# A change to a kernel

A Trainium2 kernel in raw Bass. Each change is traced through the code before it is run; then its result is given, and at the end why.

## The inputs

From the reference program:

~~~python
kernel_name = 'mk_xattn_seq_d1_seqx_r2_13e2b8'
_drawn_inputs = setup_inputs
def setup_inputs(seed: int=0):
    np.random.seed(seed)
    _w = jnp.asarray
    def _rec_inputs():
        import jax
        import jax.numpy as jnp
        _rk = jax.random.key(seed)
        x = -0.0002928 + 1 * jax.random.normal(jax.random.fold_in(_rk, 1), (8, 1024, 512), jnp.float32)
        _lenS = 1024 - jax.random.randint(jax.random.fold_in(_rk, 7), (8,), 0, max(1, 1024 // 4) + 1, jnp.int32)
        _lenS2 = 64 - jax.random.randint(jax.random.fold_in(_rk, 8), (8,), 0, max(1, 64 // 4) + 1, jnp.int32)
        _ctx_1024P = jax.random.normal(jax.random.fold_in(_rk, 11), (8, 16, 512), jnp.float32)
        _ctx_1024c = jax.random.dirichlet(jax.random.fold_in(_rk, 511), 0.3 * jnp.ones((16,), jnp.float32), (8, 64))
        _ctx_1024t = jnp.einsum('bsk,bkd->bsd', _ctx_1024c, _ctx_1024P)
        _ctx_1024t = _ctx_1024t * jax.lax.rsqrt(jnp.mean(jnp.square(_ctx_1024t)) + 1e-12) * 0.953939
        ctx_1024 = -1.39393e-06 + 0.999914 * (_ctx_1024t + 0.3 * jax.random.normal(jax.random.fold_in(_rk, 611), (8, 64, 512), jnp.float32))
        return (x, ctx_1024)
    x, ctx_1024 = _rec_inputs()
    def _L0_xattn_setup():
        import jax, jax.numpy as jnp
        import numpy as np
        D_MODEL = 512
        NUM_HEADS = 16
        D_K = D_MODEL // NUM_HEADS
        LN_EPS = 1e-05
        key = jax.random.key(seed)
        ks = jax.random.split(key, 9)
        B, S = (2, 1024)
        scale = 1.0 / np.sqrt(D_MODEL)
        return {'query': jax.random.normal(ks[0], (B, S, D_MODEL), jnp.float32), 'key': jax.random.normal(ks[1], (B, S, D_MODEL), jnp.float32), 'value': jax.random.normal(ks[2], (B, S, D_MODEL), jnp.float32), 'w_q': jax.random.normal(ks[3], (D_MODEL, D_MODEL), jnp.float32) * scale, 'w_k': jax.random.normal(ks[4], (D_MODEL, D_MODEL), jnp.float32) * scale, 'w_v': jax.random.normal(ks[5], (D_MODEL, D_MODEL), jnp.float32) * scale, 'w_o': jax.random.normal(ks[6], (D_MODEL, D_MODEL), jnp.float32) * scale, 'b_o': jnp.zeros((D_MODEL,), jnp.float32), 'ln_gamma': jnp.ones((D_MODEL,), jnp.float32), 'ln_beta': jnp.zeros((D_MODEL,), jnp.float32)}
    _L0_xattn_all = _L0_xattn_setup()
    _L0_xattn_in = {k: v for k, v in _L0_xattn_all.items() if k in ('w_q', 'w_k', 'w_v', 'w_o', 'b_o', 'ln_gamma', 'ln_beta')}
    del _L0_xattn_all
    return {'x': x, 'ctx_1024': ctx_1024, 'L0_xattn_w_q': _L0_xattn_in['w_q'], 'L0_xattn_w_k': _L0_xattn_in['w_k'], 'L0_xattn_w_v': _L0_xattn_in['w_v'], 'L0_xattn_w_o': _L0_xattn_in['w_o'], 'L0_xattn_b_o': _L0_xattn_in['b_o'], 'L0_xattn_ln_gamma': _L0_xattn_in['ln_gamma'], 'L0_xattn_ln_beta': _L0_xattn_in['ln_beta']}
def setup_inputs(seed=0):
    import zlib
    import numpy as np
    out = dict(_drawn_inputs(seed))
    spreads = {'L0_xattn_b_o': (0.0, 0.1),
     'L0_xattn_ln_gamma': (1.0, 0.2),
     'L0_xattn_ln_beta': (0.0, 0.1)}
    factors = {}
    for name, (base, spread) in spreads.items():
        noise = np.random.default_rng([zlib.crc32(name.encode()), seed]).standard_normal(out[name].shape)
        drawn = base * np.exp(spread * noise) if base else spread * noise
        out[name] = jnp.asarray(drawn.astype(out[name].dtype))
    for name, factor in factors.items():
        out[name] = (out[name] * factor).astype(out[name].dtype)
    return out
~~~

## The kernel

This version passes the check below.

~~~python
from collections import namedtuple
from contextlib import ExitStack
import concourse.bass as bass
from concourse import mybir
Step = namedtuple("Step", "c odd batch split stage1 stage2 output next_keys next_values")
def cross_attention_kernel(nc, xT, x, ctxT, wqT, wkT, wvT, woT, b_o, gamma, beta, out):
    fp32, fp32r = mybir.dt.float32, mybir.dt.float32r
    ALU, ACT, AX = mybir.AluOpType, mybir.ActivationFunctionType, mybir.AxisListType
    P = 128
    DM, ROWS = xT.shape
    CTX_ROWS = ctxT.shape[1]
    BATCHES, HEADS = 8, 16
    KEYS = CTX_ROWS // BATCHES
    DK = DM // HEADS
    KT = DM // P
    CHUNK = 512
    CHUNKS = ROWS // CHUNK
    G = KT
    HG = HEADS // G
    PAIRS = HG // 2
    TH = G * HG
    TILES = CHUNKS * G
    LAST = 4
    SCALE = float(DK) ** -0.5
    EPS = 1e-5
    assert CHUNKS == 2 * BATCHES and G == CHUNK // P and 2 * KEYS == P and KT * P == DM
    def step_of(c, odd, batch, whole=False):
        if whole:
            return Step(c, odd, batch, True, True, True, True, not odd, odd)
        return Step(c, odd, batch, 0 <= c + 2 < CHUNKS, 0 <= c + 1 < CHUNKS, 0 <= c < CHUNKS,
                    0 <= c - 1 < CHUNKS, not odd and 0 <= batch + 1 < BATCHES, odd and 0 <= batch < BATCHES)
    def all_slots(slot):
        def quarters(eng_step, before):
            for g in range(G):
                slot(eng_step, g, before if g == 0 else eng_step, (g - 1) % G)
        return quarters
    def all_steps(eng, slot):
        quarters = all_slots(slot)
        def fixed(c):
            return step_of(c, c % 2, (c + 1) // 2)
        for c in range(-2, 3):
            quarters(fixed(c), fixed(c - 1))
        with eng.Fori(1, BATCHES - 2) as i:
            even, odd = step_of(2 * i, 0, i, whole=True), step_of(2 * i + 1, 1, i + 1, whole=True)
            quarters(odd, even)
            quarters(step_of(2 * i + 2, 0, i + 1, whole=True), odd)
        for c in range(CHUNKS - 3, CHUNKS + 1):
            quarters(fixed(c), fixed(c - 1))
        slot(fixed(CHUNKS + 1), 0, fixed(CHUNKS), G - 1)
    def last_tile(st, g):
        return isinstance(st.c, int) and 4 * (st.c - 1) + g >= TILES - LAST
    def wait(eng, sem, value):
        if not isinstance(value, int) or value > 0:
            eng.wait_ge(sem, value)
    xT_v = xT.rearrange("(k p) n -> k p n", p=P)
    ctxT_v, wqT_v, wkT_v, wvT_v, woT_v = (
        a.rearrange("(k p) n -> k p n", p=P) for a in (ctxT, wqT, wkT, wvT, woT))
    with ExitStack() as ctx:
        def sb(name, shape, dt, stack=ctx):
            return stack.enter_context(nc.sbuf_tensor(name, shape, dt))
        def sem(name):
            return ctx.enter_context(nc.semaphore(name))
        wq_hi, wq_lo = sb("wq_hi", [P, KT, DM], fp32r), sb("wq_lo", [P, KT, DM], fp32r)
        wo_hi, wo_lo = sb("wo_hi", [P, KT, DM], fp32r), sb("wo_lo", [P, KT, DM], fp32r)
        keys_hi, keys_lo = sb("keys_hi", [P, G, CTX_ROWS], fp32r), sb("keys_lo", [P, G, CTX_ROWS], fp32r)
        values = sb("values", [P, BATCHES, HEADS // 2, DK], fp32)
        kbd_hi, kbd_lo = sb("kbd_hi", [P, G, HG * KEYS], fp32r), sb("kbd_lo", [P, G, HG * KEYS], fp32r)
        vbd_hi, vbd_lo = sb("vbd_hi", [P, G, PAIRS * P], fp32r), sb("vbd_lo", [P, G, PAIRS * P], fp32r)
        bias_row, gamma_row, beta_row = (sb(n, [P, DM], fp32) for n in ("bias_row", "gamma_row", "beta_row"))
        ident = sb("ident", [P, P], fp32)
        minus_half = sb("minus_half", [P, 1], fp32)
        xT_raw = sb("xT_raw", [P, KT, CHUNK], fp32)
        x_hi, x_lo = sb("x_hi", [P, 2, KT, CHUNK], fp32r), sb("x_lo", [P, 2, KT, CHUNK], fp32r)
        q_hi, q_lo = sb("q_hi", [P, 2, CHUNK], fp32r), sb("q_lo", [P, 2, CHUNK], fp32r)
        shifted = sb("shifted", [P, TH, KEYS], fp32)
        row_max, row_sum, row_inv = (sb(n, [P, TH], fp32) for n in ("row_max", "row_sum", "row_inv"))
        pT_hi, pT_lo = sb("pT_hi", [P, PAIRS, CHUNK], fp32r), sb("pT_lo", [P, PAIRS, CHUNK], fp32r)
        x_raw = sb("x_raw", [P, 2, DM], fp32)
        stats = sb("stats", [P, 2, 6], fp32)
        mean_var = sb("mean_var", [P, 2, 2], fp32)
        neg_mean, var_eps, rstd, shift = (sb(n, [P, 2], fp32) for n in ("neg_mean", "var_eps", "rstd", "shift"))
        with ExitStack() as first:
            wk_raw, wq_raw, ctx_raw, wv_raw, wo_raw = (
                sb(n, [P, KT, DM], fp32, first) for n in ("wk_raw", "wq_raw", "ctx_raw", "wv_raw", "wo_raw"))
        c_hi, c_lo = [None, None], [None, None]
        for odd in range(2):
            c_hi[odd] = sb(f"c_hi{odd}", [P, G, CHUNK], fp32r)
            c_lo[odd] = sb(f"c_lo{odd}", [P, G, CHUNK], fp32r)
        z = sb("z", [P, 2, DM], fp32)
        y = sb("y", [P, 2, DM], fp32)
        probs = sb("probs", [P, G, G, HG * KEYS], fp32)
        def ps(name, banks):
            return ctx.enter_context(nc.psum_tensor(name, [P, banks, 512], fp32))
        ps_q, ps_s, ps_t, ps_c, ps_o = ps("ps_q", 2), ps("ps_s", 2), ps("ps_t", 2), ps("ps_c", 1), ps("ps_o", 1)
        ps_k = [ps_q[:, 0, :], ps_q[:, 1, :], ps_s[:, 0, :], ps_s[:, 1, :]]
        ps_v = [ps_t[:, 0, :], ps_t[:, 1, :], ps_o[:, 0, :], ps_o[:, 0, :]]
        def output_bank(c, g):
            return ps_q[:, 0, :] if isinstance(c, int) and c >= CHUNKS - 1 and g % 2 else ps_o[:, 0, :]
        ctx_loaded, wk_loaded, wv_loaded, wq_loaded, wo_loaded = (
            [sem(f"{n}_loaded{k}") for k in range(KT)] for n in ("ctx", "wk", "wv", "wq", "wo"))
        rows_loaded = sem("rows_loaded")
        xT_loaded = [sem(f"xT_loaded{k}") for k in range(KT)]
        x_loaded = [sem(f"x_loaded{s}") for s in range(2)]
        y_stored = [sem(f"y_stored{s}") for s in range(2)]
        blocks_zeroed, ident_zeroed, ident_done = sem("blocks_zeroed"), sem("ident_zeroed"), sem("ident_done")
        keys_product, keys_hi_done, keys_lo_done = sem("keys_product"), sem("keys_hi_done"), sem("keys_lo_done")
        values_product, values_done = sem("values_product"), sem("values_done")
        wq_hi_done, wq_lo_done, wo_hi_done, wo_lo_done = (
            sem(n) for n in ("wq_hi_done", "wq_lo_done", "wo_hi_done", "wo_lo_done"))
        x_hi_done, x_lo_done = sem("x_hi_done"), sem("x_lo_done")
        q_product, q_hi_done, q_lo_done = sem("q_product"), sem("q_hi_done"), sem("q_lo_done")
        kbd_done, vbd_hi_done, vbd_lo_done = sem("kbd_done"), sem("vbd_hi_done"), sem("vbd_lo_done")
        scores_done, max_done, shifted_done, exp_done = (
            sem(n) for n in ("scores_done", "max_done", "shifted_done", "exp_done"))
        sum_done, inv_done, probs_done = sem("sum_done"), sem("inv_done"), sem("probs_done")
        pT_done, pT_hi_done, pT_lo_done = sem("pT_done"), sem("pT_hi_done"), sem("pT_lo_done")
        c_product, c_hi_done, c_lo_done = sem("c_product"), sem("c_hi_done"), sem("c_lo_done")
        o_product, biased_done, z_done = sem("o_product"), sem("biased_done"), sem("z_done")
        stats_done, mean_var_done, moments_done = sem("stats_done"), sem("mean_var_done"), sem("moments_done")
        rstd_done, shift_done, normed_done, scaled_done, y_done = (
            sem(n) for n in ("rstd_done", "shift_done", "normed_done", "scaled_done", "y_done"))
        last_scaled_done, last_y_done = sem("last_scaled_done"), sem("last_y_done")
        def value_blocks(t, half, g):
            return t[64 * half:64 * half + 64, g, :].rearrange("p (x c) -> p x c", c=64)[
                :, 0:4:3, DK * half:DK * half + DK]
        block = ctx.enter_context(nc.Block())
        @block.sync
        def _(sp):
            for k in range(KT):
                sp.dma_start(ctx_raw[:, k, :], ctxT_v[k, :, :]).then_inc(ctx_loaded[k], 16)
            for k in range(KT):
                sp.dma_start(xT_raw[:, k, :], xT_v[k, :, 0:CHUNK]).then_inc(xT_loaded[k], 16)
            for k in range(KT):
                sp.dma_start(wv_raw[:, k, :], wvT_v[k, :, :]).then_inc(wv_loaded[k], 16)
            for row, src in ((bias_row, b_o), (gamma_row, gamma), (beta_row, beta)):
                sp.dma_start(row[:, :], src.partition_broadcast(P)).then_inc(rows_loaded, 16)
            for s in range(2):
                sp.dma_start(x_raw[:, s, :], x[s * P:(s + 1) * P, :]).then_inc(x_loaded[s], 16)
            for k in range(KT):
                sp.dma_start(wo_raw[:, k, :], woT_v[k, :, :]).then_inc(wo_loaded[k], 16)
            def slot(st, g, before, gb):
                c = st.c
                tile = 4 * (c - 1) + g
                if (st.output or before.output) and (not isinstance(c, int) or 1 < tile < TILES - LAST + 2):
                    wait(sp, y_done, tile - 1)
                    sp.dma_start(out[bass.ds(P * (tile - 2), P), :], y[:, g % 2, :]).then_inc(y_stored[g % 2], 16)
                if st.output and (not isinstance(c, int) or tile + 2 < TILES):
                    wait(sp, biased_done, tile + 1)
                    sp.dma_start(x_raw[:, g % 2, :], x[bass.ds(P * (tile + 2), P), :]
                                 ).then_inc(x_loaded[g % 2], 16)
                if st.split and (not isinstance(c, int) or c + 3 < CHUNKS):
                    wait(sp, x_lo_done, 4 * (c + 2) + g + 1)
                    sp.dma_start(xT_raw[:, g, :], xT_v[g, :, bass.ds(CHUNK * (c + 3), CHUNK)]
                                 ).then_inc(xT_loaded[g], 16)
            all_steps(sp, slot)
            for n in range(LAST):
                sp.wait_ge(last_y_done, n + 1)
                tile = TILES - LAST + n
                sp.dma_start(out[P * tile:P * (tile + 1), :], y[:, tile % 2, :]).then_inc(y_stored[tile % 2], 16)
            for s in range(2):
                sp.wait_ge(y_stored[s], 16 * TILES // 2)
        @block.tensor
        def _(pe):
            for g in range(G):
                for k in range(KT):
                    if g == 0:
                        pe.wait_ge(wk_loaded[k], 16)
                        pe.wait_ge(ctx_loaded[k], 16)
                    mm = nc.tensor.matmul(ps_k[g], wk_raw[:, k, g * P:(g + 1) * P], ctx_raw[:, k, :],
                                          start=(k == 0), stop=(k == KT - 1))
                mm.then_inc(keys_product, 1)
            def project_values(first, count):
                for b2, k in (divmod(n, KT) for n in range(first, first + count)):
                    if b2 == 3 and k == 0:
                        pe.wait_ge(values_done, 3)
                    pe.wait_ge(wv_loaded[k], 16)
                    mm = nc.tensor.matmul(ps_v[b2], ctx_raw[:, k, b2 * P:(b2 + 1) * P], wv_raw[:, k, :],
                                          start=(k == 0), stop=(k == KT - 1))
                    if k == KT - 1:
                        mm.then_inc(values_product, 1)
            def three_passes(dst, pairs, first=True, last=True):
                passes = [p for (l_hi, l_lo), (r_hi, r_lo) in pairs
                          for p in ((l_lo, r_hi), (l_hi, r_lo), (l_hi, r_hi))]
                for n, (lhs, rhs) in enumerate(passes):
                    mm = nc.tensor.matmul(dst, lhs, rhs, start=(first and n == 0),
                                          stop=(last and n == len(passes) - 1))
                return mm
            def slot(st, g, before, gb):
                c = st.c
                if st.stage1:
                    n = 4 * (c + 1) + g
                    par = 1 - st.odd
                    if g == 0:
                        wait(pe, x_lo_done, n + 4)
                        if isinstance(c, int) and c == -1:
                            pe.wait_ge(wq_lo_done, KT)
                    if isinstance(c, int) and c == -1:
                        pe.wait_ge(keys_lo_done, g + 1)
                    wait(pe, q_lo_done, n - 1)
                    three_passes(ps_q[:, g % 2, :], [
                        ((wq_hi[:, k, g * P:(g + 1) * P], wq_lo[:, k, g * P:(g + 1) * P]),
                         (x_hi[:, par, k, :], x_lo[:, par, k, :])) for k in range(KT)]).then_inc(q_product, 1)
                if isinstance(c, int) and c == -1:
                    project_values(2 * g, 2)
                if st.stage2:
                    n = 4 * c + g
                    wait(pe, probs_done, n + 1)
                    wait(pe, pT_lo_done, n)
                    if isinstance(c, int) and c == 0 and g == 0:
                        pe.wait_ge(ident_done, 1)
                        pe.wait_ge(values_done, 2)
                    for pair in range(PAIRS):
                        for t in range(G):
                            mm = nc.tensor.transpose(ps_t[:, pair, t * P:(t + 1) * P],
                                                     probs[:, g, t, pair * P:(pair + 1) * P], ident[:, :])
                    mm.then_inc(pT_done, 1)
                if isinstance(c, int) and c == 0:
                    project_values(8 + 2 * g, 1)
                if st.output:
                    n = 4 * (c - 1) + g
                    par = 1 - st.odd
                    if g == 0:
                        wait(pe, c_lo_done, n + 3)
                        if isinstance(c, int) and c == 1:
                            pe.wait_ge(wo_lo_done, KT)
                    if isinstance(c, int) and c == 1 and g == 0:
                        pe.wait_ge(values_done, 4)
                    if isinstance(c, int) and c >= CHUNKS - 1 and (c, g) != (CHUNKS - 1, 0):
                        pe.wait_ge(z_done, n - 1)
                        pe.wait_ge(q_lo_done, 4 * CHUNKS)
                    else:
                        wait(pe, z_done, n)
                    groups = [((c_hi[par][:, k, g * P:(g + 1) * P], c_lo[par][:, k, g * P:(g + 1) * P]),
                               (wo_hi[:, k, :], wo_lo[:, k, :])) for k in range(KT)]
                    three_passes(output_bank(c, g), groups[:-1], last=False)
                    if g == 0:
                        wait(pe, c_lo_done, n + 4)
                    three_passes(output_bank(c, g), groups[-1:], first=False).then_inc(o_product, 1)
                if st.stage1:
                    n = 4 * (c + 1) + g
                    wait(pe, q_lo_done, n + 1)
                    if st.odd:
                        wait(pe, kbd_done, 4 * st.batch + g + 1)
                    wait(pe, shifted_done, n)
                    for t in range(G):
                        rows = slice(t * P, (t + 1) * P)
                        mm = three_passes(ps_s[:, t // 2, (t % 2) * HG * KEYS:(t % 2 + 1) * HG * KEYS], [
                            ((q_hi[:, g % 2, rows], q_lo[:, g % 2, rows]),
                             (kbd_hi[:, g, :], kbd_lo[:, g, :]))])
                    mm.then_inc(scores_done, 1)
                if isinstance(c, int) and c == 0:
                    project_values(9 + 2 * g, 1)
                if st.stage2:
                    n = 4 * c + g
                    wait(pe, pT_lo_done, n + 1)
                    wait(pe, c_lo_done, n)
                    if not st.odd:
                        wait(pe, vbd_lo_done, 4 * st.batch + g + 1)
                    three_passes(ps_c[:, 0, :], [
                        ((vbd_hi[:, g, pair * P:(pair + 1) * P], vbd_lo[:, g, pair * P:(pair + 1) * P]),
                         (pT_hi[:, pair, :], pT_lo[:, pair, :])) for pair in range(PAIRS)]).then_inc(c_product, 1)
            all_steps(pe, slot)
        @block.scalar
        def _(act):
            def to_hi(dst, src):
                return nc.scalar.activation(dst, src, ACT.Copy)
            for k in range(KT):
                act.dma_start(wk_raw[:, k, :], wkT_v[k, :, :]).then_inc(wk_loaded[k], 16)
            for k in range(KT):
                act.dma_start(wq_raw[:, k, :], wqT_v[k, :, :]).then_inc(wq_loaded[k], 16)
            for k in range(KT):
                act.wait_ge(wq_loaded[k], 16)
                to_hi(wq_hi[:, k, :], wq_raw[:, k, :]).then_inc(wq_hi_done, 1)
            def enter_values(batch, c, g):
                wait(act, c_product, 4 * c + g + 1)
                if isinstance(c, int) and c == -1:
                    act.wait_ge(values_done, 1)
                for half in range(2):
                    src = values[64 * half:64 * half + 64, bass.ds(batch, 1), PAIRS * g:PAIRS * (g + 1), :]
                    last = to_hi(value_blocks(vbd_hi, half, g), src.rearrange("p b r d -> p (b r) d"))
                last.then_inc(vbd_hi_done, 1)
            def slot(st, g, before, gb):
                c, cb = st.c, before.c
                if before.stage2:
                    if gb == 0:
                        wait(act, o_product, 4 * (cb - 1))
                    wait(act, c_product, 4 * cb + gb + 1)
                    to_hi(c_hi[before.odd][:, gb, :], ps_c[:, 0, :]).then_inc(c_hi_done, 1)
                if st.split:
                    wait(act, xT_loaded[g], 16 * (c + 3))
                    if g == 0:
                        wait(act, q_product, 4 * c + 4)
                    to_hi(x_hi[:, st.odd, g, :], xT_raw[:, g, :]).then_inc(x_hi_done, 1)
                if isinstance(c, int) and c == -2:
                    act.wait_ge(keys_product, g + 1)
                    to_hi(keys_hi[:, g, :], ps_k[g]).then_inc(keys_hi_done, 1)
                if st.stage1:
                    n = 4 * (c + 1) + g
                    wait(act, scores_done, n - 1)
                    wait(act, q_product, n + 1)
                    to_hi(q_hi[:, g % 2, :], ps_q[:, g % 2, :]).then_inc(q_hi_done, 1)
                if before.stage1:
                    n = 4 * (cb + 1) + gb
                    wait(act, pT_done, n - 3)
                    wait(act, shifted_done, n + 1)
                    nc.scalar.activation(probs[:, gb, :, :].rearrange("p t (h k) -> p (t h) k", k=KEYS),
                                         shifted[:, :, :], ACT.Exp, scale=SCALE).then_inc(exp_done, 1)
                if st.stage2:
                    wait(act, c_product, 4 * c + g)
                    wait(act, pT_done, 4 * c + g + 1)
                    to_hi(pT_hi[:, :, :], ps_t[:, :, :]).then_inc(pT_hi_done, 1)
                if before.output and not last_tile(before, gb):
                    n = 4 * (cb - 1) + gb
                    s = gb % 2
                    wait(act, shift_done, n + 1)
                    wait(act, y_stored[s], 16 * (2 * (cb - 1) + gb // 2))
                    nc.scalar.activation(y[:, s, :], z[:, s, :], ACT.Identity, bias=shift[:, s:s + 1],
                                         scale=rstd[:, s:s + 1]).then_inc(normed_done, 1)
                if before.next_keys:
                    wait(act, scores_done, 4 * (cb + 1) + gb + 1)
                    if isinstance(cb, int) and cb == -2:
                        act.wait_ge(keys_lo_done, gb + 1)
                        act.wait_ge(blocks_zeroed, 4)
                    for whole, bd in ((keys_hi, kbd_hi), (keys_lo, kbd_lo)):
                        for j in range(HG):
                            rows = slice(DK * j, DK * j + DK)
                            last = to_hi(bd[rows, gb, KEYS * j:KEYS * (j + 1)],
                                         whole[rows, gb, bass.ds(KEYS * (before.batch + 1), KEYS)].bitcast(fp32))
                    last.then_inc(kbd_done, 1)
                if isinstance(c, int) and c in (-1, 0) and g % 2:
                    b2 = 2 * (c + 1) + g // 2
                    act.wait_ge(values_product, b2 + 1)
                    for b in range(2):
                        for half in range(2):
                            src = ps_v[b2][KEYS * b:KEYS * (b + 1), :].rearrange(
                                "p (r h d) -> p r h d", h=2, d=DK)[:, :, half, :]
                            last = nc.scalar.activation(
                                values[64 * half:64 * half + 64, 2 * b2 + b, :, :], src, ACT.Copy)
                    last.then_inc(values_done, 1)
                if before.next_values:
                    enter_values(before.batch, cb, gb)
                if isinstance(c, int) and c == 0:
                    act.wait_ge(wo_loaded[g], 16)
                    to_hi(wo_hi[:, g, :], wo_raw[:, g, :]).then_inc(wo_hi_done, 1)
            all_steps(act, slot)
        @block.vector
        def _(dve):
            def to_lo(dst, whole, hi):
                return nc.vector.tensor_tensor(dst, whole, hi.bitcast(fp32), ALU.subtract)
            scores = ps_s[:, :, :].rearrange("p b (r k) -> p (b r) k", k=KEYS)
            for t in (kbd_hi, kbd_lo, vbd_hi, vbd_lo):
                nc.vector.memset(t[:, :, :].bitcast(fp32), 0.0).then_inc(blocks_zeroed, 1)
            for k in range(KT):
                dve.wait_ge(wq_hi_done, k + 1)
                to_lo(wq_lo[:, k, :], wq_raw[:, k, :], wq_hi[:, k, :]).then_inc(wq_lo_done, 1)
            def enter_values(batch, g):
                dve.wait_ge(vbd_hi_done, 4 * batch + g + 1)
                for half in range(2):
                    src = values[64 * half:64 * half + 64, bass.ds(batch, 1), PAIRS * g:PAIRS * (g + 1), :]
                    last = to_lo(value_blocks(vbd_lo, half, g), src.rearrange("p b r d -> p (b r) d"),
                                 value_blocks(vbd_hi, half, g))
                last.then_inc(vbd_lo_done, 1)
            def slot(st, g, before, gb):
                c, cb = st.c, before.c
                if isinstance(c, int) and c == -2:
                    dve.wait_ge(keys_hi_done, g + 1)
                    to_lo(keys_lo[:, g, :], ps_k[g], keys_hi[:, g, :]).then_inc(keys_lo_done, 1)
                if before.output:
                    dve.wait_ge(stats_done, 4 * (cb - 1) + gb + 1)
                if before.stage1:
                    dve.wait_ge(scores_done, 4 * (cb + 1) + gb + 1)
                    nc.vector.tensor_reduce(row_max[:, :], scores, axis=AX.X, op=ALU.max).then_inc(max_done, 1)
                if before.output:
                    nc.vector.bn_aggr(mean_var[:, gb % 2, :], stats[:, gb % 2, :]).then_inc(mean_var_done, 1)
                if before.stage1:
                    n = 4 * (cb + 1) + gb
                    dve.wait_ge(max_done, n + 1)
                    wait(dve, exp_done, n)
                    nc.vector.tensor_tensor(shifted[:, :, :], scores,
                                            row_max[:, :].unsqueeze(2).to_broadcast([P, TH, KEYS]),
                                            ALU.subtract).then_inc(shifted_done, 1)
                if before.output:
                    s = gb % 2
                    dve.wait_ge(mean_var_done, 4 * (cb - 1) + gb + 1)
                    nc.vector.tensor_scalar(var_eps[:, s:s + 1], mean_var[:, s, 1:2], EPS, None, ALU.add)
                    nc.vector.tensor_scalar(neg_mean[:, s:s + 1], mean_var[:, s, 0:1], -1.0, None,
                                            ALU.mult).then_inc(moments_done, 1)
                if last_tile(before, gb):
                    s = gb % 2
                    n = 4 * (cb - 1) + gb - (TILES - LAST)
                    dve.wait_ge(y_stored[s], 16 * ((TILES - LAST + n) // 2))
                    nc.vector.scalar_tensor_tensor(out=y[:, s, :], in0=z[:, s, :], scalar=mean_var[:, s, 0:1],
                                                   in1=gamma_row[:, :], op0=ALU.subtract, op1=ALU.mult
                                                   ).then_inc(last_scaled_done, 1)
                if before.stage2:
                    dve.wait_ge(c_hi_done, 4 * cb + gb + 1)
                    to_lo(c_lo[before.odd][:, gb, :], ps_c[:, 0, :], c_hi[before.odd][:, gb, :]).then_inc(c_lo_done, 1)
                if st.stage1:
                    dve.wait_ge(q_hi_done, 4 * (c + 1) + g + 1)
                    to_lo(q_lo[:, g % 2, :], ps_q[:, g % 2, :], q_hi[:, g % 2, :]).then_inc(q_lo_done, 1)
                if before.stage1:
                    n = 4 * (cb + 1) + gb
                    dve.wait_ge(exp_done, n + 1)
                    nc.vector.tensor_reduce(row_sum[:, :], probs[:, gb, :, :].rearrange(
                        "p t (h k) -> p (t h) k", k=KEYS), axis=AX.X, op=ALU.add).then_inc(sum_done, 1)
                if st.stage2:
                    dve.wait_ge(pT_hi_done, 4 * c + g + 1)
                    to_lo(pT_lo[:, :, :], ps_t[:, :, :], pT_hi[:, :, :]).then_inc(pT_lo_done, 1)
                if before.stage1:
                    n = 4 * (cb + 1) + gb
                    dve.wait_ge(sum_done, n + 1)
                    wait(dve, probs_done, n)
                    nc.vector.reciprocal(row_inv[:, :], row_sum[:, :]).then_inc(inv_done, 1)
                if before.next_values:
                    enter_values(before.batch, gb)
                if st.output:
                    n = 4 * (c - 1) + g
                    s = g % 2
                    dve.wait_ge(o_product, n + 1)
                    dve.wait_ge(biased_done, n + 1)
                    nc.vector.tensor_tensor(z[:, s, :], output_bank(c, g), z[:, s, :], ALU.add).then_inc(z_done, 1)
                    dve.wait_ge(z_done, n + 1)
                    nc.vector.bn_stats(stats[:, s, :], z[:, s, :]).then_inc(stats_done, 1)
                if last_tile(before, gb):
                    s = gb % 2
                    n = 4 * (cb - 1) + gb - (TILES - LAST)
                    dve.wait_ge(last_scaled_done, n + 1)
                    dve.wait_ge(rstd_done, TILES - LAST + n + 1)
                    nc.vector.scalar_tensor_tensor(out=y[:, s, :], in0=y[:, s, :], scalar=rstd[:, s:s + 1],
                                                   in1=beta_row[:, :], op0=ALU.mult, op1=ALU.add
                                                   ).then_inc(last_y_done, 1)
                if isinstance(c, int) and c == 0:
                    dve.wait_ge(wo_hi_done, g + 1)
                    to_lo(wo_lo[:, g, :], wo_raw[:, g, :], wo_hi[:, g, :]).then_inc(wo_lo_done, 1)
            all_steps(dve, slot)
        @block.gpsimd
        def _(pool):
            nc.gpsimd.memset(minus_half[:, :], -0.5)
            nc.gpsimd.memset(ident[:, :], 0.0).then_inc(ident_zeroed, 1)
            pool.wait_ge(ident_zeroed, 1)
            nc.gpsimd.affine_select(out=ident[:, :], in_=ident[:, :], compare_op=ALU.not_equal, fill=1.0,
                                    base=0, pattern=[[-1, P]], channel_multiplier=1).then_inc(ident_done, 1)
            pool.wait_ge(ident_done, 1)
            def add_bias(c, g):
                n = 4 * (c - 1) + g
                s = g % 2
                if isinstance(c, int) and c == 1 and g == 0:
                    pool.wait_ge(rows_loaded, 48)
                wait(pool, x_loaded[s], 16 * (2 * (c - 1) + g // 2 + 1))
                if isinstance(c, int) and n - 2 >= TILES - LAST:
                    pool.wait_ge(last_scaled_done, n - 1 - (TILES - LAST))
                else:
                    wait(pool, normed_done, n - 1)
                nc.gpsimd.tensor_tensor(z[:, s, :], x_raw[:, s, :], bias_row[:, :], ALU.add
                                        ).then_inc(biased_done, 1)
            def slot(st, g, before, gb):
                c, cb = st.c, before.c
                in_last_step = isinstance(c, int) and c == CHUNKS
                if in_last_step and g != 1:
                    add_bias(c, g)
                if st.split:
                    n = 4 * (c + 2) + g
                    pool.wait_ge(x_hi_done, n + 1)
                    nc.gpsimd.tensor_tensor(x_lo[:, st.odd, g, :], xT_raw[:, g, :],
                                            x_hi[:, st.odd, g, :].bitcast(fp32), ALU.subtract
                                            ).then_inc(x_lo_done, 1)
                if before.output:
                    n = 4 * (cb - 1) + gb
                    s = gb % 2
                    pool.wait_ge(moments_done, n + 1)
                    nc.gpsimd.tensor_tensor(rstd[:, s:s + 1], var_eps[:, s:s + 1], minus_half[:, :], ALU.pow
                                            ).then_inc(rstd_done, 1)
                if before.output and not last_tile(before, gb):
                    pool.wait_ge(rstd_done, n + 1)
                    nc.gpsimd.tensor_tensor(shift[:, s:s + 1], neg_mean[:, s:s + 1], rstd[:, s:s + 1], ALU.mult
                                            ).then_inc(shift_done, 1)
                if st.output and not in_last_step:
                    add_bias(c, g)
                if in_last_step and g == 0:
                    add_bias(c, 1)
                if before.stage1:
                    pool.wait_ge(inv_done, 4 * (cb + 1) + gb + 1)
                    part = probs[:, gb, :, :].rearrange("p t (h k) -> p (t h) k", k=KEYS)
                    nc.gpsimd.tensor_tensor(part, part, row_inv[:, :].unsqueeze(2).to_broadcast([P, TH, KEYS]),
                                            ALU.mult).then_inc(probs_done, 1)
                if before.output and not last_tile(before, gb):
                    n = 4 * (cb - 1) + gb
                    s = gb % 2
                    pool.wait_ge(normed_done, n + 1)
                    nc.gpsimd.tensor_tensor(y[:, s, :], y[:, s, :], gamma_row[:, :], ALU.mult
                                            ).then_inc(scaled_done, 1)
                    pool.wait_ge(scaled_done, n + 1)
                    nc.gpsimd.tensor_tensor(y[:, s, :], y[:, s, :], beta_row[:, :], ALU.add
                                            ).then_inc(y_done, 1)
            all_steps(pool, slot)
def kernel(x, ctx_1024, L0_xattn_w_q, L0_xattn_w_k, L0_xattn_w_v, L0_xattn_w_o, L0_xattn_b_o,
           L0_xattn_ln_gamma, L0_xattn_ln_beta):
    import numpy as np
    import concourse.bacc as bacc
    from concourse.bass_utils import run_bass_kernel_spmd
    x = np.asarray(x)
    rows = x.reshape(-1, x.shape[-1])
    ctx_rows = np.asarray(ctx_1024).reshape(-1, x.shape[-1])
    arrays = {"xT": rows.T, "x": rows, "ctxT": ctx_rows.T,
              "wqT": np.asarray(L0_xattn_w_q).T, "wkT": np.asarray(L0_xattn_w_k).T,
              "wvT": np.asarray(L0_xattn_w_v).T, "woT": np.asarray(L0_xattn_w_o).T,
              "b_o": np.asarray(L0_xattn_b_o), "gamma": np.asarray(L0_xattn_ln_gamma),
              "beta": np.asarray(L0_xattn_ln_beta)}
    arrays = {f"in_{name}": np.ascontiguousarray(a) for name, a in arrays.items()}
    nc = bacc.Bacc("TRN2", target_bir_lowering=False, num_devices=1)
    args = [nc.dram_tensor(name, a.shape, mybir.dt.from_np(a.dtype), kind="ExternalInput").ap()
            for name, a in arrays.items()]
    out = nc.dram_tensor("out", rows.shape, mybir.dt.from_np(rows.dtype), kind="ExternalOutput").ap()
    cross_attention_kernel(nc, *args, out)
    result = run_bass_kernel_spmd(nc, [arrays], core_ids=[0])
    return result.results[0]["out"].reshape(x.shape)
~~~

## The check

Each version is built for the chip and then run in the instruction-level simulator with its race detector on. The run must end, and the outputs must be finite and agree with the reference within bounds. A version can fail by a data race, a semaphore race, a deadlock, NaN or inf, wrong values, a read of memory that it has not written, or a refusal by the build. The simulator fills memory that was never written with NaN and refuses most reads of bytes that still belong to an earlier tile.

## Change 1, to the kernel above

~~~diff
--- before.py
+++ after.py
@@ -20,7 +20,7 @@
     PAIRS = HG // 2
     TH = G * HG
     TILES = CHUNKS * G
-    LAST = 4
+    LAST = 7
     SCALE = float(DK) ** -0.5
     EPS = 1e-5
     assert CHUNKS == 2 * BATCHES and G == CHUNK // P and 2 * KEYS == P and KT * P == DM
~~~

### Trace

1. There is one hunk: `LAST = 4` becomes `LAST = 7`. With `TILES` = 64, `TILES - LAST` goes from 60 to 57. It moves `last_tile`, the bound of SP's store in its slot, SP's closing `for n in range(LAST)`, the branch in `add_bias`, and the counts on `last_scaled_done`, `last_y_done` and `y_stored`. The buffers are `y`, `z`, `x_raw`, `mean_var` and `rstd`. No shape and no PSUM bank changes.

2. Which tiles take the tail path? `last_tile` needs an integer c and `4 * (st.c - 1) + g >= 57`. Tile 57 is c=15, g=1, and tiles 60 to 63 are c=16. The closing loop of `all_steps` runs c = 13..16 with plain integers, so all seven tiles 57..63 are recognised on ACT, DVE and Pool alike. This closes.

3. Do the ordinary stores still match their producers? SP's condition `1 < tile < TILES - LAST + 2` is tile 2..58, which stores tiles 0..56. The last one waits `y_done` ≥ 57, and Pool increments `y_done` for tiles 0..56, which is 57 times. In the closing loop, tile = 57 + n uses `y[:, tile % 2, :]`, and DVE writes `y[:, s, :]` with s = gb % 2, which has the same parity. Counts agree.

4. Does `add_bias` wait on reachable counts? For n = 58, n - 2 = 56 is below 57, so it waits `normed_done` ≥ 57, reached by tile 56. For n = 59 the other branch gives `last_scaled_done` ≥ 1 (tile 57). For n = 60 it is 2 (tile 58), for n = 61 it is 3 (tile 59), for n = 62 it is 4, and for n = 63 it is 5. Each names the tile that held the same `z` slot, so the reuse of `z` is guarded.

5. Does DVE's overwrite of `y` wait for the right store? The line is `dve.wait_ge(y_stored[s], 16 * ((TILES - LAST + n) // 2))`.
   - Tile 57: s=1, 16·28 = 448. Odd tiles 1..55 are 28 stores, all in the ordinary range. Met.
   - Tile 58: s=0, 16·29 = 464. Even tiles 0..56 are 29 stores, all ordinary. Met.
   - Tile 59: s=1, 16·29 = 464. Ordinary odd stores give only 448; the 29th is the store of tile 57.

   So who issues the store of tile 57? Only the closing loop on SP, after `all_steps(sp, slot)` has returned.

6. Can SP leave `all_steps` without tile 59 having been scaled? At c=16, g=1 the tile is 61. `st.output` holds, and `tile + 2 < TILES` is 63 < 64, so SP executes `wait(sp, biased_done, tile + 1)`, which is `biased_done` ≥ 62. Increments to `biased_done` come one per tile in the order 0, 1, ..., 60, 61: at c=16 Pool calls `add_bias(c, 0)`, and later in that same slot `add_bias(c, 1)`. The 62nd is tile 61. By step 4 that one first waits `last_scaled_done` ≥ 3, the scaling of tile 59.

7. The cycle is then: SP at tile 61 waits for Pool's bias of tile 61; Pool waits for DVE's scaling of tile 59; DVE, in slot c=16, g=0 (before c=15, gb=3), waits `y_stored[1]` ≥ 464; that increment needs SP's closing loop. Could any other increment of `y_stored[1]` fill the count? Both incrementing lines are SP's; the slot line stops at tile 56, whose parity is even. No other source exists, so the cycle holds on every schedule.

8. Why did 60 avoid this? With `LAST` = 4 the first tail tile needing a closing store is 62 (16·31 on `y_stored[0]`, tile 60's store). SP's largest bias wait is still tile 61's, which takes `normed_done` ≥ 60 and so needs no tail scaling. The closing loop was therefore reachable.

9. Could a race arise before the stall? Tiles 57 and 58 write `y` after the stores of 55 and 56 as in step 5. Their `z` is ready by `z_done` on the same DVE stream, with `stats_done` and `mean_var_done` waited. `last_y_done` for tile 57 waits `last_scaled_done` ≥ 1 and `rstd_done` ≥ 58. `output_bank` does not depend on `LAST`. The operands of `scalar_tensor_tensor` are the same SBUF tensors as before. Nothing earlier fails.

10. Forecast: the counts and buffer reuse are consistent, but the tail is longer than SP's order of work allows. SP's `biased_done` ≥ 62, Pool's `last_scaled_done` ≥ 3 and DVE's `y_stored[1]` ≥ 464 wait on one another, with the store of tile 57 queued behind SP's wait. The run should stop in a deadlock.

Verdict before the run: it deadlocks (chance of passing: 2 in 100).

### Result

The version deadlocked.

~~~text
DeadlockException: Deadlock detected!
simulate(): machine quiescent with 15 timeline(s) still parked — deadlock:
  Core 0: PL waits for DVE, DVE waits for SP, SP waits for PL.
  The program has branches, so an instruction said to be still to come may never run.
  Core 0: PL is stuck at I-5125 (TensorTensor, kernel.py:454): last_scaled_done (Sem173) is 2 and must be >= 3. DVE I-4531 (TensorScalarPtr, kernel.py:392) would add 1, but DVE is stuck at it; 4 more instructions would add to it.
  Core 0: DVE is stuck at I-4531 (TensorScalarPtr, kernel.py:392): y_stored1 (Sem128) is 448 and must be >= 464. SP I-437 (DMACopy, kernel.py:159) would add 16, but comes 1 instruction after I-435, where 
~~~

## Trying a fix

Step 7 found this cycle: PL has last_scaled_done 2 and needs 3, DVE has y_stored1 448 and needs 464, and SP waits for PL. The cut message shows SP parked before I-437. Tail stores must enter SP's slots, because the closing loop starts too late for seven tiles.

~~~diff
--- before.py
+++ after.py
@@ -142,6 +142,9 @@
                 c = st.c
                 tile = 4 * (c - 1) + g
-                if (st.output or before.output) and (not isinstance(c, int) or 1 < tile < TILES - LAST + 2):
-                    wait(sp, y_done, tile - 1)
+                if (st.output or before.output) and (not isinstance(c, int) or tile > 1):
+                    if isinstance(c, int) and tile - 2 >= TILES - LAST:
+                        sp.wait_ge(last_y_done, tile - 1 - (TILES - LAST))
+                    else:
+                        wait(sp, y_done, tile - 1)
                     sp.dma_start(out[bass.ds(P * (tile - 2), P), :], y[:, g % 2, :]).then_inc(y_stored[g % 2], 16)
                 if st.output and (not isinstance(c, int) or tile + 2 < TILES):
@@ -154,5 +157,5 @@
                                  ).then_inc(xT_loaded[g], 16)
             all_steps(sp, slot)
-            for n in range(LAST):
+            for n in range(LAST - 1, LAST):
                 sp.wait_ge(last_y_done, n + 1)
                 tile = TILES - LAST + n
~~~

SP slot 59 now stores tile 57 after last_y_done 1, which DVE reaches in slot 58, so y_stored[1] gets 464 before tile 59 is scaled. The final slot, 64, stores tile 62 and the closing loop stores tile 63, giving 32 stores per parity. The new waits could delay the x_raw loads into another cycle, but each names work of the preceding DVE slot, whose inputs were requested earlier. A hidden race in the longer tail is the remaining risk. Chance of passing: 93 in 100.

The patched version passed the check.

The pass confirms that the run ends without a race and with right values once tiles 57 to 62 are stored from SP's slots and tile 63 after them; it was not run on a chip. The patch cures the fault and keeps `LAST = 7`. Each `last_y_done` wait guards the data that its store reads. In slots 59 to 61 it also holds back the `x_raw` load that SP issues after it, as the `y_done` wait does in the earlier slots; no load needs that order, but it closes no cycle. Neither hunk was tested alone. No other printed place needs mending.

## Why change 1 failed

A queue issues its work in program order, so a store placed after a loop cannot release a wait on which that loop itself depends. With `LAST = 4`, no wait in SP's slots depended on a store of the closing loop.

A chip would be harmed too: no other increment exists for these waits, and the Trainium skill's page on debugging hangs lists unsatisfiable semaphore waits as a cause.

The trace in hindsight. The forecast of a deadlock was right, and steps 5 to 7 decided it. Recounted, step 4's waits of 1 to 5 for tiles 59 to 63 hold, and so does step 8. The result also settles that nothing stopped the run before this cycle, as step 9 held. The patched version keeps `LAST = 7` and every count on the semaphores, and moves only the issue of the tail stores; its pass shows that the longer tail itself hid no second fault that this check finds.

To carry over. When a change lengthens a tail whose stores are issued only after a loop on the same queue, check whether any wait left in that loop depends, through other engines, on one of those stores: here the highest `biased_done` wait against the first `y_stored` count that needs a closing store.
